# A change to a kernel

A Trainium2 kernel in raw Bass. Each change is traced through the code before it is run; then its result is given, and at the end why.

## The kernel

This version passes the check below. Parts that the changes do not touch are left out, as marked.

~~~python
from contextlib import ExitStack
import concourse.bass as bass
from concourse import mybir
ALU = mybir.AluOpType
ACT = mybir.ActivationFunctionType
AX_X = mybir.AxisListType.X
F32 = mybir.dt.float32
F32R = mybir.dt.float32r
BF16 = mybir.dt.bfloat16
F16 = mybir.dt.float16
I32 = mybir.dt.int32
I16 = mybir.dt.int16
P = 128
D = 1024
HID = 512
# ... lines 16 to 18 left out
T = -(-N // P)
NP = T * P
KT = D // P
WT_TILES = KT
WIN = 32
QW = P // WIN
WINDOWS = T * QW
CHUNKS = 5
# ... lines 27 to 31 left out
HT = T // 2
BANK = 512
GRP = 2
# ... lines 35 to 37 left out
TANH_LEAD = 3
# ... lines 39 to 41 left out
KIB = 1024
def build_program(nc, x, src, dst, edge_weight, w1, b1, gate_w, gate_b, bias1, w2, b2, w3, att, out):
# ... lines 44 to 46 left out
    R_Y = base
    R_W = R_Y + 80 * KIB
    R_C = R_W + 64 * KIB
    R_X = R_C + T * NP * 2
    R_S = R_X + 32 * KIB
    places = [R_S]
    def at(name, shape, dtype, offset):
        return nc.alloc_sbuf_tensor_at(name, shape, dtype, offset=offset)
# ... lines 55 to 62 left out
    def sem(name):
        return ctx.enter_context(nc.semaphore(name))
    def sems(name, n):
        return [sem(f"{name}{i}") for i in range(n)]
    ps = ctx.enter_context(nc.psum_tensor("ps", [P, 8 * BANK], F32))
# ... lines 68 to 73 left out
    xres = [at(f"xres{b}", [P, D], F32, R_X + (8 + 4 * b) * KIB) for b in range(2)]
# ... lines 75 to 98 left out
    y_all = at("y_all", [P, T, 2, D], F32R, R_Y + 64 * KIB)
# ... lines 100 to 102 left out
    att_all = at("att_all", [P, 2 * D], F32, R_X + 8 * KIB)
# ... lines 104 to 114 left out
    countT = at("countT", [P, T, NP], I16, R_C)
    count = at("count", [P, T, NP], I16, R_C)
    o = [R_W]
    def build(name, shape, dtype):
        size = 4 if dtype in (F32, I32) else 2
        for n in shape[1:]:
            size *= n
        offset = o[0]
# ... lines 123 to 129 stand in the diff
    count_f = [build(f"count_f{b}", [P, NP], F32) for b in range(2)]
    count_row = [build(f"count_row{b}", [P, NP], I16) for b in range(2)]
    weight_row = [build(f"weight_row{b}", [P, D], F32) for b in range(2)]
    ends_raw = [build(f"ends_raw{b}", [P, 2, QW * CHUNKS], I32) for b in range(2)]
    ends = [build(f"ends{b}", [P, 2, QW * CHUNKS], F32) for b in range(2)]
    ew = [build(f"ew{b}", [P, QW * CHUNKS], F32) for b in range(2)]
    ew_rest = [build(f"ew_rest{b}", [P, 2, QW * CHUNKS], F32) for b in range(2)]
    ew_part = [build(f"ew_part{b}", [P, 3, QW * CHUNKS], BF16) for b in range(2)]
# ... lines 138 to 143 left out
    zeros = small("zeros", [P, P], BF16)
# ... lines 145 to 151 left out
    dis = small("dis", [P, 2, T], F32)
# ... lines 153 to 164 left out
    rden = small("rden", [P, GRP, 2], F32)
    row_all = small("row_all", [P, D], F32)
# ... lines 167 to 172 left out
    xin_landed = sems("xin_landed", 2)
# ... lines 174 to 178 left out
    h_transposed = sems("h_transposed", 2)
    hT_hi_ready = sem("hT_hi_ready")
    hT_lo_ready = sem("hT_lo_ready")
    product_ready = sems("product_ready", 2)
    product_read = sems("product_read", 2)
    w_landed = sems("w_landed", 4)
    w_hi_ready = sem("w_hi_ready")
    w_lo_ready = sem("w_lo_ready")
    res_landed = sems("res_landed", 2)
    res_added = sem("res_added")
    stored = sems("stored", 2)
# ... lines 190 to 196 left out
    dense = [Dense(n) for n in range(4)]
# ... lines 198 to 203 left out
    ends_landed = sems("ends_landed", 2)
    ends_ready = sem("ends_ready")
    sel_ready = sem("sel_ready")
# ... lines 207 to 213 stand in the diff
    count_transposed = sems("count_transposed", 2)
    countT_ready = sem("countT_ready")
    count_row_ready = sem("count_row_ready")
    count_stored = sems("count_stored", 2)
    weights_stored = sems("weights_stored", 2)
# ... lines 219 to 228 left out
    gen_countT_ready = sem("gen_countT_ready")
    gen_row_ready = sem("gen_row_ready")
    gen_stored = sem("gen_stored")
# ... lines 232 to 237 stand in the diff
    gates_ready = sem("gates_ready")
    u_spread = sem("u_spread")
    g_hi_ready = sem("g_hi_ready")
# ... lines 241 to 245 left out
    mask_used = sems("mask_used", SLOTS)
    sum_ready = sem("sum_ready")
    sum_read = sem("sum_read")
    half_landed = sems("half_landed", 4)
    half_added = sem("half_added")
    half_stored = sems("half_stored", 2)
# ... lines 252 to 254 left out
    cnt_used = sems("cnt_used", SLOTS)
# ... lines 256 to 259 left out
    agg_read = sem("agg_read")
    agg_chain = sem("agg_chain")
    agg_landed = sems("agg_landed", 2)
    agg_stored = sems("agg_stored", 2)
# ... lines 264 to 287 left out
    gat_landed = sems("gat_landed", 2)
    gat_added = sem("gat_added")
    gat_stored = sems("gat_stored", 2)
# ... lines 291 to 293 left out
    NHALF = [1, 2, 2, 2]
    W_RAW = [w1_raw, wt_raw, w_raw, w_raw]
# ... lines 296 to 302 stand in the diff
        for k in ks:
            if k % 2 == 0:
                act.wait_ge(w_landed[k // 2], 16 * (d.n + 1))
            nc.scalar.activation(W_HI[d.n][:, k, :], W_RAW[d.n][:, k, :], ACT.Copy).then_inc(w_hi_ready, 1)
    def split_dve(dve, d, ks):
        for k in ks:
            dve.wait_ge(w_hi_ready, KT * d.n + k + 1)
            nc.vector.tensor_tensor(W_LO[d.n][:, k, :], W_RAW[d.n][:, k, :], W_HI[d.n][:, k, :].bitcast(F32),
                                    ALU.subtract).then_inc(w_lo_ready, 1)
    def stats_dve(dve, d, i, b):
        t = 2 * i + b
        dve.wait_ge(xin_landed[b], 16 * d.pairs(i + 1))
        for half in range(2):
            nc.vector.bn_stats(stats[b][:, half, :], xin[b][:, half * 512:(half + 1) * 512]).then_inc(ln_chain, 1)
        settled(dve, ln_chain, LN_STEPS * d.tiles(t) + 2)
        nc.vector.bn_aggr(mv[b][:, :], stats[b][:, :, :].rearrange("p a s -> p (a s)")).then_inc(ln_chain, 1)
        dve.wait_ge(ln_chain, LN_STEPS * d.tiles(t) + 3)
        nc.vector.tensor_scalar(ln[b][:, 0:1], mv[b][:, 1:2], EPS_LN, None, ALU.add).then_inc(var_ready, 1)
    def scale_dve(dve, d, i, b):
        t = 2 * i + b
        ve, root, r0, q, c, scale = (ln[b][:, j:j + 1] for j in range(6))
        dve.wait_ge(root_ready, d.tiles(t + 1))
        nc.vector.reciprocal(r0, root).then_inc(ln_chain, 1)
        dve.wait_ge(ln_chain, LN_STEPS * d.tiles(t) + 4)
        nc.vector.scalar_tensor_tensor(q, r0, r0, ve, ALU.mult, ALU.mult).then_inc(ln_chain, 1)
        dve.wait_ge(ln_chain, LN_STEPS * d.tiles(t) + 5)
        nc.vector.tensor_scalar(c, q, -0.5, 1.5, ALU.mult, ALU.add).then_inc(ln_chain, 1)
        dve.wait_ge(ln_chain, LN_STEPS * d.tiles(t) + 6)
        nc.vector.tensor_tensor(scale, r0, c, ALU.mult).then_inc(ln_chain, 1)
        dve.wait_ge(ln_chain, LN_STEPS * d.tiles(t) + 7)
        nc.vector.tensor_scalar(q, mv[b][:, 0:1], scale, -1.0, ALU.mult, ALU.mult).then_inc(scale_ready, 1)
    def root_act(act, d, i, b):
        act.wait_ge(var_ready, d.tiles(2 * i + b + 1))
        nc.scalar.activation(ln[b][:, 1:2], ln[b][:, 0:1], ACT.Sqrt).then_inc(root_ready, 1)
    def h_act(act, d, i, b):
        act.wait_ge(scale_ready, d.tiles(2 * i + b + 1))
        nc.scalar.activation(xin[b][:, :], xin[b][:, :], ACT.Relu, bias=ln[b][:, 3:4],
                             scale=ln[b][:, 5:6]).then_inc(h_ready, 1)
# ... lines 341 to 358 left out
    def product_pe(pe, d, i, b, first, transpose_next):
        t = 2 * i + b
        hi, lo = W_HI[d.n], W_LO[d.n]
        pe.wait_ge(hT_lo_ready, d.tiles(t + 1))
        pe.wait_ge(product_read[b], d.pairs(i))
        for k in range(KT):
            if k == KT // 2 and transpose_next is not None:
                transpose_next()
            if first:
                pe.wait_ge(w_lo_ready, KT * d.n + k + 1)
# ... lines 369 to 375 stand in the diff
        last.then_inc(product_ready[b], 1)
    def dense_pe(pe, d, nxt=None, free=None, late=None, aside=None):
        if d.n == 0:
            transpose_pe(pe, d, 0, 0)
        if free is not None:
            free(0)
        product_pe(pe, d, 0, 0, True, lambda: transpose_pe(pe, d, 0, 1))
        if free is not None:
            free(1)
        product_pe(pe, d, 0, 1, False, lambda: transpose_pe(pe, d, 1, 0))
        begin = 1
        if aside is not None:
            product_pe(pe, d, 1, 0, False, lambda: transpose_pe(pe, d, 1, 1))
            product_pe(pe, d, 1, 1, False, lambda: (transpose_pe(pe, d, 2, 0), aside()))
            begin = 2
        with pe.Fori(begin, HT - 1) as i:
            product_pe(pe, d, i, 0, False, lambda: transpose_pe(pe, d, i, 1))
            product_pe(pe, d, i, 1, False, lambda: transpose_pe(pe, d, i + 1, 0))
        product_pe(pe, d, HT - 1, 0, False, lambda: transpose_pe(pe, d, HT - 1, 1))
        product_pe(pe, d, HT - 1, 1, False, late if nxt is None else lambda: transpose_pe(pe, nxt, 0, 0))
    def dense_dve(dve, d, finish, nxt=None, late=None, asides=None):
# ... lines 397 to 404 left out
        def two_tiles(i, behind=(None, None)):
# ... lines 406 to 417 left out
        with dve.Fori(begin, HT - 1) as i:
            two_tiles(i)
        if nxt is not None:
            stats_dve(dve, nxt, 0, 0)
# ... lines 422 to 430 stand in the diff
        if late is not None:
            late()
        finish(HT - 1, 1)
    def dense_act(act, d, finish, nxt=None, late=None):
        if d.n == 0:
            root_act(act, d, 0, 0)
            h_act(act, d, 0, 0)
# ... lines 438 to 441 left out
        with act.Fori(0, HT - 1) as i:
            for b in range(2):
                root_act(act, d, i + 1, b)
                transposed_act(act, d, i + b, 1 - b)
                h_act(act, d, i + 1, b)
                finish(i, b)
        if nxt is not None:
            root_act(act, nxt, 0, 0)
# ... lines 450 to 459 stand in the diff
        if late is not None:
            late()
# ... lines 462 to 472 left out
    def _(sp):
# ... lines 474 to 484 left out
        def load_edges(i, b):
            for j in range(QW):
                start = sp.value_load(starts[0:1, bass.ds(QW * (2 * i + b) + j, 1)], min_val=0, max_val=E - CAP)
                cols = slice(j * CHUNKS, (j + 1) * CHUNKS)
                for to, of in ((ends_raw[b][:, 0, cols], src), (ends_raw[b][:, 1, cols], dst), (ew[b][:, cols], edge_weight)):
                    sp.dma_start(to, of[bass.ds(start, CAP)].rearrange("(p c) -> p c", c=CHUNKS)).then_inc(ends_landed[b], 16)
# ... lines 491 to 497 left out
        for b in range(2):
            sp.wait_ge(product_read[b], d.pairs(HT))
# ... lines 500 to 539 left out
        sp.dma_start(row_all[:, :], bias1.partition_broadcast(P)).then_inc(bias1_landed, 16)
# ... lines 541 to 552 left out
        sp.dma_start(row_all[:, :], b2.partition_broadcast(P)).then_inc(b2_landed, 16)
# ... lines 554 to 557 left out
        with sp.Fori(0, HT) as i:
# ... lines 559 to 562 left out
            sp.wait_ge(agg_read, 2 * GRP + T)
            sp.dma_start(count[:, bass.ds(2 * i, 2), :], count_dram[bass.ds(2 * i * P, 2 * P), :].rearrange("(t p) s -> p t s", p=P)
                         ).then_inc(count_landed, 16)
        def load3(i, b):
            sp.dma_start(xres[b][:, :], x3_dram[rows(2 * i + b), :]).then_inc(gat_landed[b], 16)
        def store3(i, b):
            settled(sp, gat_added, 2 * i + b + 1)
            sp.dma_start(out[rows(2 * i + b), :], xres[b][:, :]).then_inc(gat_stored[b], 16)
# ... lines 571 to 579 left out
        for half in range(2):
            sp.wait_ge(gat_added, T + half)
            cols = slice(half * HID, (half + 1) * HID)
            sp.dma_start(out[(T - 1) * P:N, cols], xres[1][0:N - (T - 1) * P, cols]).then_inc(gat_stored[1], 16)
        sp.wait_ge(gat_stored[1], 16 * (HT + 1))
    @block.gpsimd
    def _(pool):
        nc.gpsimd.memset(ones[:, :], 1.0).then_inc(consts_done, 1)
        nc.gpsimd.memset(zeros[:, :], 0.0).then_inc(consts_done, 1)
# ... lines 589 to 599 left out
        nc.gpsimd.tensor_copy(iota_h[:, :], iota_f[:, :]).then_inc(iota_done, 1)
        d = dense[0]
        def first_half(i, b, n):
            if not isinstance(i, int) or i > 0:
                settled(pool, stored[b], 16 * d.pairs(i))
            pool.dma_start(xres[b][0:n, 0:HID], x[bass.ds((2 * i + b) * P, n), 0:HID]).then_inc(res_landed[b], 16)
            settled(pool, res_landed[b], 16 * d.pairs(i + 1))
            settled(pool, product_read[b], d.pairs(i + 1))
            nc.gpsimd.tensor_tensor(xres[b][:, 0:HID], xres[b][:, 0:HID], g[:, bass.ds(2 * i + b, 1), :].rearrange("p a n -> p (a n)"),
                                    ALU.add).then_inc(res_added, 1)
            settled(pool, res_added, d.tiles(2 * i + b + 1))
            pool.dma_start(x1_dram[rows(2 * i + b), 0:HID], xres[b][:, 0:HID]).then_inc(stored[b], 16)
# ... lines 612 to 671 left out
        half = [xres[c % 2][:, c // 2 * HID:(c // 2 + 1) * HID] for c in range(4)]
        def load_half(t):
            n = min(P, N - t * P)
            pool.dma_start(half[t % 4][0:n, :], x[t * P:t * P + n, HID:D]).then_inc(half_landed[t % 4], 16)
# ... lines 676 to 679 left out
        for t in range(T):
            pool.wait_ge(half_landed[t % 4], 16 * (t // 4 + 1))
            pool.wait_ge(sum_read, T * (GATES - 1) + t + 1)
            nc.gpsimd.tensor_tensor(half[t % 4], half[t % 4], g[:, t, :], ALU.add).then_inc(half_added, 1)
            pool.wait_ge(half_added, t + 1)
            pool.dma_start(x1_dram[t * P:(t + 1) * P, HID:D], half[t % 4]).then_inc(half_stored[t % 2], 16)
# ... lines 686 to 689 left out
        def load1(i, b):
            pool.dma_start(xres[b][:, :], x1_dram[rows(2 * i + b), :]).then_inc(res_landed[b], 16)
        def store1(i, b):
            t = 2 * i + b
            settled(pool, product_read[b], d.pairs(i + 1))
            nc.gpsimd.tensor_tensor(xres[b][:, :], xres[b][:, :], row_all[:, :], ALU.add).then_inc(res_added, 1)
            settled(pool, res_added, d.tiles(t + 1))
            pool.dma_start(x2_dram[rows(t), :], xres[b][:, :]).then_inc(stored[b], 16)
# ... lines 698 to 708 left out
        def load2(i, b):
            pool.dma_start(xres[b][:, :], x2_dram[rows(2 * i + b), :]).then_inc(agg_landed[b], 16)
        def store2(i, b):
            settled(pool, agg_read, 2 * GRP + 2 * i + b + 1)
            pool.dma_start(x3_dram[rows(2 * i + b), :], xres[b][:, :]).then_inc(agg_stored[b], 16)
# ... lines 714 to 722 left out
        pool.dma_start(att_all[:, :], att.rearrange("a n -> (a n)").partition_broadcast(P)).then_inc(att_landed, 16)
        def sum_e(grp, s, first):
# ... lines 725 to 730 left out
            elif s < T - 1:
                nc.gpsimd.tensor_tensor(e_part[:, :], e_part[:, :], att_e[s][:, :], ALU.add).then_inc(e_summed, 1)
            else:
                if not first:
                    settled(pool, gat_ready, GRP * grp)
                nc.gpsimd.tensor_tensor(e_sum[:, :], e_part[:, :], att_e[s][:, :], ALU.add).then_inc(e_summed, 1)
# ... lines 737 to 741 left out
    COUNTS = ps[:, 0:NP]
    WEIGHTS = ps[:, 3 * BANK:3 * BANK + D]
    COUNT_T = ps[:, 5 * BANK:5 * BANK + NP]
    BLOCKS = [(0, BANK), (BANK, 2 * BANK), (2 * BANK, NP)]
    SUMS = [ps[:, k * BANK:(k + 1) * BANK] for k in range(HT)]
    U_ALL = ps[:, HT * BANK:HT * BANK + HALF]
# ... lines 748 to 773 stand in the diff
            nc.scalar.activation(countT[:, :, bass.ds(a * P, P)], COUNT_T.rearrange("p (s n) -> p s n", n=P),
                                 ACT.Copy).then_inc(countT_ready, 1)
        take_rows(0, 0, True)
        take_rows(0, 1, True)
        with act.Fori(1, WT_TILES // 2) as i:
# ... lines 779 to 784 left out
        with act.If(whole == 0):
# ... lines 786 to 790 left out
            with act.Fori(0, T) as a:
                act.wait_ge(gen_summed, a + 1)
                act.wait_ge(gen_stored, 32 * a + 1)
                nc.scalar.activation(count_f[0][:, :], COUNTS, ACT.Copy,
                                     accum_out=deg[:, bass.ds(a, 1)]).then_inc(gen_copied, 1)
                nc.scalar.activation(weight_row[0][:, :], WEIGHTS, ACT.Copy).then_inc(gen_copied, 1)
                act.wait_ge(gen_transposed, a + 1)
                nc.scalar.activation(countT[:, :, bass.ds(a * P, P)], COUNT_T.rearrange("p (s n) -> p s n", n=P),
                                     ACT.Copy).then_inc(gen_countT_ready, 1)
            act.wait_ge(gen_countT_ready, T + 1)
# ... lines 801 to 806 stand in the diff
        def tanh(q, r, h, s):
            k = s % SLOTS
# ... lines 809 to 813 left out
            nc.scalar.activation(mask[k][:, :], U_ALL, ACT.Tanh, bias=v[:, s:s + 1]).then_inc(tanh_ready, 1)
# ... lines 815 to 818 left out
        def half_act(q, r, h, split, last=False):
            for s in range(T):
# ... lines 821 to 824 left out
                if s < T - TANH_LEAD:
                    tanh(q, r, h, s + TANH_LEAD)
                elif not last:
                    tanh(q + 1, r + h, 1 - h, s + TANH_LEAD - T)
                if isinstance(q, int) and q == 0 and s + 2 < T:
                    g_split(s + 2)
# ... lines 831 to 840 stand in the diff
                    t = s - HT
                    act.wait_ge(sum_read, HT * q - HT + t + 1)
# ... lines 843 to 848 left out
        for b in range(2):
            act.wait_ge(product_ready[b], dense[0].pairs(HT))
            act.wait_ge(product_read[b], dense[0].pairs(HT))
# ... lines 852 to 857 left out
        with act.Fori(0, GATES - 1) as r:
# ... lines 859 to 862 left out
        dense_act(act, dense[1], lambda i, b: None, dense[2])
        def y_act(d, i, b):
# ... lines 865 to 874 stand in the diff
            act.wait_ge(cnt_used[s % SLOTS], 2 * grp + s // SLOTS)
            nc.scalar.activation(cnt2[s % SLOTS][:, :], countT[:, s, bass.ds(grp * GC, GC)],
# ... lines 877 to 901 left out
        def gat_take(m, j, cols=ALL, first=True):
            act.wait_ge(gat_ready, m + 1)
            if first:
                nc.scalar.activation(rden[:, j, 0:1], DEN[j][:, 0:1], ACT.Copy).then_inc(den_taken, 1)
            nc.scalar.activation(gat_sums[j][:, cols], AGG[j][:, cols], ACT.Copy).then_inc(gat_read, 1)
        def elu_act(m, j, cols=ALL):
            act.wait_ge(gat_neg_ready, m + 1)
            nc.scalar.activation(elu_neg[j][:, cols], elu_neg[j][:, cols], ACT.Exp).then_inc(gat_exp_ready, 1)
            nc.scalar.activation(gat_sums[j][:, cols], gat_sums[j][:, cols], ACT.Relu,
                                 scale=rden[:, j, 1:2]).then_inc(gat_pos_ready, 1)
# ... lines 912 to 927 left out
        def attention_start():
            act.wait_ge(al_spread, 1)
            nc.scalar.activation(al_all[:, 0:AL_FIRST * P], TRANSPOSED, ACT.Copy).then_inc(al_all_ready, 1)
# ... lines 931 to 939 left out
        for half in range(2):
            cols = slice(half * HID, (half + 1) * HID)
            gat_take(T - 1 + half, 1, cols, half == 0)
            elu_act(T - 1 + half, 1, cols)
    @block.vector
    def _(dve):
        dve.wait_ge(consts_done, 4)
        d0 = dense[0]
# ... lines 948 to 958 stand in the diff
                sel[b][:, 0, :, :].rearrange("p (j c) i -> p j c i", c=CHUNKS),
# ... lines 960 to 974 stand in the diff
            cols = slice(quarter * n, (quarter + 1) * n)
            dve.wait_ge(firsts_done, 1)
# ... lines 977 to 980 left out
        def window_starts():
            dve.wait_ge(below_summed, 1)
            nc.vector.tensor_reduce(below_n[0:1, :], ps[0:1, 0:DG * WINDOWS].rearrange("p (c w) -> p w c", w=WINDOWS), AX_X,
                                    ALU.add).then_inc(below_chain, 1)
            dve.wait_ge(below_chain, 1)
            nc.vector.tensor_scalar(starts[0:1, :], below_n[0:1, :], float(E - CAP), None, ALU.min).then_inc(starts_ready, 1)
        def first_selections():
            dve.wait_ge(iota_done, 2)
            select(0, 0)
            onehots(0, 0, None, range(2))
# ... lines 991 to 1001 stand in the diff
            nc.vector.tensor_tensor_reduce(gate_scratch[:, :], g[:, t, :], gw[:, 0:HID], 1.0, 0.0, ALU.mult, ALU.add,
                                           u[:, t:t + 1]).then_inc(u_ready, 1)
            dve.wait_ge(u_ready, count + 1)
            nc.vector.tensor_tensor_reduce(gate_scratch[:, :], g[:, t, :], gw[:, HID:2 * HID], 1.0, gb_col[:, 0:1], ALU.mult, ALU.add,
                                           v[:, t:t + 1]).then_inc(gates_ready, 1)
        def g_rest(t, done):
            dve.wait_ge(g_hi_ready, done + 1)
            nc.vector.scalar_tensor_tensor(g_lo[:, t, :], g[:, t, :], dis[:, 0, t:t + 1], g_hi[:, t, :].bitcast(F32),
                                           ALU.mult, ALU.subtract).then_inc(g_lo_ready, 1)
# ... lines 1011 to 1018 stand in the diff
        nc.vector.tensor_scalar(complete[:, :], ps[:, 0:1], float(E), None, ALU.is_equal).then_inc(complete_ready, 1)
        dve.wait_ge(complete_ready, 1)
        whole = dve.value_load(complete[0:1, 0:1], min_val=0, max_val=1)
        with dve.If(whole == 0):
            dsel = sel[0][:, :, :, :].rearrange("p k a i -> p k (a i)").rearrange("p k (c m) -> p k c m", m=P)
            STEPS = 8
            with dve.Fori(0, T) as a:
                with dve.Fori(0, GENERAL_CHUNKS) as c:
# ... lines 1027 to 1029 left out
                    nc.vector.tensor_copy(ends[0][0:EP, :, 0:CHUNKS], ends_raw[0][0:EP, :, 0:CHUNKS]).then_inc(gen_chain, 1)
# ... lines 1031 to 1059 left out
        nc.vector.tensor_scalar(norm[:, 1, :], deg[:, :], 1.0, None, ALU.add).then_inc(norm_chain, 1)
        dve.wait_ge(norm_root_ready, 1)
        nc.vector.reciprocal(dis[:, :, :], norm_root[:, :, :]).then_inc(norm_chain, 1)
        dve.wait_ge(norm_chain, 3)
        nc.vector.tensor_tensor(norm_step[:, :, :], dis[:, :, :], dis[:, :, :], ALU.mult).then_inc(norm_chain, 1)
        dve.wait_ge(norm_chain, 4)
        nc.vector.tensor_tensor(norm_step[:, :, :], norm_step[:, :, :], norm[:, :, :], ALU.mult).then_inc(norm_chain, 1)
        dve.wait_ge(norm_chain, 5)
        nc.vector.tensor_scalar(norm_step[:, :, :], norm_step[:, :, :], -0.5, 1.5, ALU.mult, ALU.add).then_inc(norm_chain, 1)
        dve.wait_ge(norm_chain, 6)
        nc.vector.tensor_tensor(dis[:, :, :], dis[:, :, :], norm_step[:, :, :], ALU.mult).then_inc(dis_ready, 1)
        dve.wait_ge(dis_ready, 1)
        def mask_of(q, h, s):
            k = s % SLOTS
            dve.wait_ge(tanh_ready, T * q + s + 1)
            nc.vector.tensor_tensor(mask[k][:, :], mask[k][:, :], countT[:, s, h * HALF:(h + 1) * HALF], ALU.mult).then_inc(mask_ready, 1)
# ... lines 1076 to 1079 left out
        def take_sums(q, h):
            for dd in range(HT):
# ... lines 1082 to 1086 left out
                nc.vector.scalar_tensor_tensor(g[:, t, :], SUMS[dd], dis[:, 0, t:t + 1], g[:, t, :],
                                               ALU.mult, ALU.add).then_inc(sum_read, 1)
        def half_dve(q, h, nxt, last=False):
            if nxt is not None:
                dve.wait_ge(gw_landed, 16 * (nxt + 1))
                if h == 1:
                    nc.vector.tensor_copy(gb_col[:, :], gb[:, bass.ds(nxt, 1)]).then_inc(gb_chain, 1)
            for s in range(T):
                if s < T - 2:
                    mask_of(q, h, s + 2)
                elif not last:
                    mask_of(q + 1, 1 - h, s + 2 - T)
                mask_rest(q, s)
# ... lines 1100 to 1109 stand in the diff
                    if s < HT:
                        gates(s + HT, s + HT)
                    if s + 2 < T:
                        g_rest(s + 2, s + 2)
                if nxt is None:
                    continue
                if 1 <= s < 1 + HT:
                    t = s - 1 + (HT if h == 0 else 0)
                    if s == 1:
                        dve.wait_ge(sum_read, HT * q)
                        dve.wait_ge(gb_chain, nxt + 1)
# ... lines 1121 to 1131 left out
        with dve.Fori(0, GATES - 1) as r:
# ... lines 1133 to 1135 left out
        transposed_dve(dve, dense[1], 0, 0)
        take_sums(2 * GATES - 1, 1)
        d1 = dense[1]
# ... lines 1139 to 1145 stand in the diff
        dense_dve(dve, d1, residual, dense[2])
        d2 = dense[2]
# ... lines 1148 to 1154 stand in the diff
        def gcn_out(grp, j):
            t = GRP * grp + j
            sums = AGG2[grp % 2][j]
# ... lines 1158 to 1161 left out
            nc.vector.scalar_tensor_tensor(sums, sums, dis[:, 1, t:t + 1], row_all[:, :], ALU.mult, ALU.add).then_inc(agg_chain, 1)
            dve.wait_ge(agg_chain, t + 1)
            dve.wait_ge(agg_landed[j], 16 * (grp + 1))
            nc.vector.scalar_tensor_tensor(xres[j][:, :], sums, 0.0, xres[j][:, :], ALU.max, ALU.add).then_inc(agg_read, 1)
# ... lines 1166 to 1176 left out
        dve.sem_inc(agg_read, 2 * GRP)
        for grp in range(GROUPS):
            if grp == 2:
                split_dve(dve, dense[3], range(KT))
            if grp == GROUPS - 1:
                for b in range(2):
                    stats_dve(dve, dense[3], 0, b)
                    scale_dve(dve, dense[3], 0, b)
                transposed_dve(dve, dense[3], 0, 0)
            low_counts(grp)
            for j in range(GRP):
                gcn_out(grp, j)
        d3 = dense[3]
# ... lines 1190 to 1201 stand in the diff
            nc.vector.tensor_copy(al[:, bass.ds(t, 1)], al_col[b][:, 0:1]).then_inc(al_copied, 1)
            nc.vector.tensor_copy(ar[:, bass.ds(t, 1)], al_col[b][:, 1:2]).then_inc(al_ready, 1)
        def logits(grp, s):
            if not isinstance(grp, int) or grp > 0:
                dve.wait_ge(att_used, T * (grp - 1) + s + 1)
            nc.vector.tensor_scalar(att_e[s][:, :], al_all[:, bass.ds(grp * GC, GC)], ar[:, s:s + 1], None, ALU.add).then_inc(logit_ready, 1)
            dve.wait_ge(logit_ready, T * grp + s + 1)
            nc.vector.scalar_tensor_tensor(att_e[s][:, :], att_e[s][:, :], SLOPE, att_e[s][:, :], ALU.mult, ALU.max).then_inc(leaky_ready, 1)
        def att_of(grp, s):
            dve.wait_ge(exp_ready, T * grp + s + 1)
            nc.vector.tensor_tensor(att_e[s][:, :], att_e[s][:, :], count[:, s, bass.ds(grp * GC, GC)], ALU.mult).then_inc(att_e_ready, 1)
# ... lines 1213 to 1218 left out
        def elu_start(m, j, cols=ALL, first=True):
            if first:
                dve.wait_ge(den_taken, m + 1)
                nc.vector.tensor_scalar(rden[:, j, 0:1], rden[:, j, 0:1], EPS_GAT, None, ALU.add).then_inc(gat_chain, 1)
                dve.wait_ge(gat_chain, GAT_STEPS * m + 1)
                nc.vector.reciprocal(rden[:, j, 1:2], rden[:, j, 0:1]).then_inc(gat_chain, 1)
# ... lines 1225 to 1228 left out
        def elu_end(m, grp, j, cols=ALL):
# ... lines 1230 to 1235 left out
            nc.vector.tensor_tensor(xres[j][:, cols], elu_neg[j][:, cols], gat_sums[j][:, cols], ALU.add).then_inc(gat_added, 1)
# ... lines 1237 to 1254 left out
        def attention_start():
            dve.wait_ge(al_ready, AL_FIRST)
# ... lines 1257 to 1263 left out
        dense_dve(dve, d3, scores, late=attention_start)
# ... lines 1265 to 1271 left out
        for half in range(2):
# ... lines 1273 to 1276 left out
    def _(pe):
# ... lines 1278 to 1284 left out
        dense_pe(pe, dense[0], aside=sum_below)
        for b in range(2):
            pe.wait_ge(product_read[b], dense[0].pairs(HT))
        def rows_pe(i, b, weights):
            a = 2 * i + b
# ... lines 1290 to 1301 stand in the diff
                    if c == 0:
                        pe.wait_ge(weights_copied, a)
                    for lo, hi in BLOCKS[:2]:
# ... lines 1305 to 1313 stand in the diff
                last = nc.tensor.transpose(COUNT_T[:, s * P:(s + 1) * P], count_f[b][:, s * P:(s + 1) * P], ident[:, :])
            last.then_inc(count_transposed[b], 1)
        rows_pe(0, 0, True)
        rows_pe(0, 1, True)
        with pe.Fori(1, WT_TILES // 2) as i:
# ... lines 1319 to 1323 left out
        nc.tensor.matmul(ps[:, 0:1], ones[:, :], captured[:, :], start=True, stop=True).then_inc(captured_summed, 1)
# ... lines 1325 to 1396 left out
        dense_pe(pe, dense[1], dense[2], lambda b: pe.wait_ge(sum_read, T * GATES - 1 + b))
# ... lines 1398 to 1411 left out
        def gcn_pe(grp, sums):
            for s in range(T):
# ... lines 1414 to 1418 left out
                pe.wait_ge(product_read[s % 2], dense[2].pairs(s // 2 + 1))
                pe.wait_ge(cnt_ready, T * grp + s + 1)
                for j in range(GRP):
                    if s == 0:
                        pe.wait_ge(agg_read, GRP * grp + j + 1)
                        pe.wait_ge(product_read[0], dense[2].pairs(HT))
                    left = cnt2[k][:, j * P:(j + 1) * P]
# ... lines 1426 to 1432 left out
        with pe.Fori(0, GROUPS // 2) as i:
# ... lines 1434 to 1436 left out
        def spread_al(tiles):
            pe.wait_ge(al_copied, tiles[-1] + 1)
            for t in tiles:
# ... lines 1440 to 1446 stand in the diff
                for n in ns:
                    for right in rights:
                        last = nc.tensor.matmul(AGG[j][:, n * BANK:(n + 1) * BANK], left, right[:, n * BANK:(n + 1) * BANK],
                                                start=(s == 0 and len(rights) == 2 and right is y_hi[s]),
# ... lines 1451 to 1454 left out
        def gat_pe(grp, first):
            for s in range(T):
                if first:
                    pe.wait_ge(product_read[s % 2], dense[3].pairs(s // 2 + 1))
# ... lines 1459 to 1462 left out
                for j in range(GRP):
                    if s == 0 and not first:
                        pe.wait_ge(gat_read, GRP * grp - GRP + j + 1)
# ... lines 1466 to 1473 left out
        for s in range(T):
            pe.wait_ge(att_lo_ready, T * (GROUPS - 1) + s + 1)
            if s == 0:
                pe.wait_ge(gat_read, T - GRP)
# ... lines 1478 to 1501 left out
~~~

## The check

Each version is built for the chip and then run in the instruction-level simulator with its race detector on. The run must end, and the outputs must be finite and agree with the reference within bounds. A version can fail by a data race, a semaphore race, a deadlock, NaN or inf, wrong values, a read of memory that it has not written, or a refusal by the build. The simulator fills memory that was never written with NaN and refuses most reads of bytes that still belong to an earlier tile.

## Change 1, to the kernel above

~~~diff
--- before.py
+++ after.py
@@ -123,7 +123,9 @@
         o[0] += -(-size // 32) * 32
         assert o[0] <= R_C, name
         return at(name, shape, dtype, offset)
-    onehot = [[build(f"onehot{r}_{j}", [P, NP], BF16) for j in range(QW)] for r in range(2)]
+    onehot = [[build(f"onehot{c}_{j}", [P, NP], BF16) for j in range(QW)] for c in range(2)]
+    onehot += [[at(f"onehot{c}_{j}", [P, NP], BF16, R_Y + 20 * KIB + ((c - 2) * QW + j) * NP * 2) for j in range(QW)]
+               for c in range(2, CHUNKS)]
     sel = [build(f"sel{b}", [P, 4, QW * CHUNKS, WIN], BF16) for b in range(2)]
     iota_f = build("iota_f", [P, NP], F32)
     iota_h = build("iota_h", [P, NP], F16)
@@ -207,7 +209,7 @@
     parts_chain = sem("parts_chain")
     wsel_ready = sem("wsel_ready")
     onehot_ready = sem("onehot_ready")
-    onehot_used = sems("onehot_used", 2)
+    onehot_used = sems("onehot_used", CHUNKS)
     counts_ready = sem("counts_ready")
     counts_copied = sem("counts_copied")
     weights_copied = sem("weights_copied")
@@ -232,6 +234,7 @@
     built = sem("built")
     norm_chain = sem("norm_chain")
     norm_root_ready = sem("norm_root_ready")
+    tanh_idle = sem("tanh_idle")
     dis_ready = sem("dis_ready")
     gw_landed = sem("gw_landed")
     u_ready = sem("u_ready")
@@ -296,7 +299,8 @@
     W_HI = [w1_hi, wt_hi, w_hi, w_hi]
     W_LO = [w1_lo, wt_lo, w_lo, w_lo]
     TRANSPOSED = ps[:, 6 * BANK:8 * BANK]
-    PRODUCT = [ps[:, (2 + 2 * b) * BANK:(4 + 2 * b) * BANK] for b in range(2)]
+    PRODUCTS = [ps[:, (2 + 2 * b) * BANK:(4 + 2 * b) * BANK] for b in range(2)]
+    PRODUCT = [PRODUCTS, PRODUCTS, PRODUCTS, PRODUCTS[::-1]]
     def rows(t):
         return bass.ds(t * P, P)
     def split_act(act, d, ks):
@@ -369,7 +373,7 @@
             for left, rights in ((hT_hi[b], (hi, lo)), (hT_lo[b], (hi,))):
                 for half in range(NHALF[d.n]):
                     for right in rights:
-                        last = nc.tensor.matmul(PRODUCT[b][:, half * BANK:(half + 1) * BANK], left[:, k, :],
+                        last = nc.tensor.matmul(PRODUCT[d.n][b][:, half * BANK:(half + 1) * BANK], left[:, k, :],
                                                 right[:, k, half * BANK:(half + 1) * BANK],
                                                 start=(k == 0 and left is hT_hi[b] and right is hi),
                                                 stop=(k == KT - 1 and left is hT_lo[b]))
@@ -422,9 +426,10 @@
         transposed_dve(dve, d, HT - 1, 1)
         if nxt is not None:
             scale_dve(dve, nxt, 0, 0)
+            split_dve(dve, nxt, range(KT // 2))
         finish(HT - 1, 0)
         if nxt is not None:
-            split_dve(dve, nxt, range(KT))
+            split_dve(dve, nxt, range(KT // 2, KT))
             stats_dve(dve, nxt, 0, 1)
             transposed_dve(dve, nxt, 0, 0)
             scale_dve(dve, nxt, 0, 1)
@@ -450,10 +455,11 @@
         transposed_act(act, d, HT - 1, 1)
         if nxt is not None:
             h_act(act, nxt, 0, 0)
+            act.wait_ge(half_added, T)
+            split_act(act, nxt, range(KT // 2))
         finish(HT - 1, 0)
         if nxt is not None:
-            act.wait_ge(half_added, T)
-            split_act(act, nxt, range(KT))
+            split_act(act, nxt, range(KT // 2, KT))
             root_act(act, nxt, 0, 1)
             transposed_act(act, nxt, 0, 0)
             h_act(act, nxt, 0, 1)
@@ -748,26 +754,23 @@
     AGG2 = [[ps[:, (4 * c + 2 * j) * BANK:(4 * c + 2 * j + 2) * BANK] for j in range(GRP)] for c in range(2)]
     AL_FIRST = T - 2
     EARLY = 2
-    AGG = [ps[:, 2 * j * BANK:(2 * j + 2) * BANK] for j in range(GRP)]
-    DEN = [ps[:, (4 + j) * BANK:(4 + j) * BANK + 2] for j in range(GRP)]
-    def use_of(m):
-        return m % 2, m // 2
+    AGG = [ps[:, 4 * j * BANK:(4 * j + 2) * BANK] for j in range(GRP)]
+    DEN = [ps[:, (2 + j) * BANK:(2 + j) * BANK + 2] for j in range(GRP)]
     @block.scalar
     def _(act):
         dense_act(act, dense[0], lambda i, b: None)
         def take_rows(i, b, weights):
             a = 2 * i + b
-            ring, use = use_of(CHUNKS * b + CHUNKS - 1)
             act.wait_ge(count_transposed[b], i)
             act.wait_ge(count_row_ready, 2 * i)
             if weights:
                 act.wait_ge(counts_ready, a + 1)
             else:
-                act.wait_ge(onehot_used[ring], CHUNKS * i + use + 1)
+                act.wait_ge(onehot_used[CHUNKS - 1], a + 1)
             nc.scalar.activation(count_f[b][:, :], COUNTS, ACT.Copy,
                                  accum_out=deg[:, bass.ds(a, 1)]).then_inc(counts_copied, 1)
             if weights:
-                act.wait_ge(onehot_used[ring], CHUNKS * i + use + 1)
+                act.wait_ge(onehot_used[CHUNKS - 1], a + 1)
                 act.wait_ge(weights_stored[b], 16 * i)
                 nc.scalar.activation(weight_row[b][:, :], WEIGHTS, ACT.Copy).then_inc(weights_copied, 1)
             act.wait_ge(count_transposed[b], i + 1)
@@ -801,6 +804,7 @@
         act.sem_inc(built, 1)
         act.wait_ge(norm_chain, 2)
         nc.scalar.activation(norm_root[:, :, :], norm[:, :, :], ACT.Sqrt).then_inc(norm_root_ready, 1)
+        nc.scalar.activation(rden[:, 0, 0:1], zeros[:, 0:1], ACT.Tanh).then_inc(tanh_idle, 1)
         def g_split(t):
             nc.scalar.activation(g_hi[:, t, :], g[:, t, :], ACT.Identity,
                                  scale=dis[:, 0, t:t + 1]).then_inc(g_hi_ready, 1)
@@ -831,10 +835,11 @@
                 if last:
                     if s >= T - KT:
                         split_act(act, dense[1], [s - (T - KT)])
-                    if s in (HT, HT + 2):
-                        root_act(act, dense[1], 0, (s - HT) // 2)
-                    if s in (HT + 1, HT + 3):
-                        h_act(act, dense[1], 0, (s - HT) // 2)
+                    if s == T - TANH_LEAD:
+                        root_act(act, dense[1], 0, 0)
+                        root_act(act, dense[1], 0, 1)
+                    if s >= T - TANH_LEAD + 1:
+                        h_act(act, dense[1], 0, s - (T - TANH_LEAD + 1))
                 if not split:
                     continue
                 if h == 1 and s >= HT:
@@ -865,10 +870,10 @@
             t = 2 * i + b
             act.wait_ge(product_ready[b], d.pairs(i + 1))
             if d.n == 2:
-                nc.scalar.activation(y_all[:, bass.ds(t, 1), 0, :].rearrange("p a n -> p (a n)"), PRODUCT[b], ACT.Identity,
+                nc.scalar.activation(y_all[:, bass.ds(t, 1), 0, :].rearrange("p a n -> p (a n)"), PRODUCT[d.n][b], ACT.Identity,
                                      scale=dis[:, 1, bass.ds(t, 1)]).then_inc(y_hi_ready, 1)
             else:
-                nc.scalar.activation(y_all[:, bass.ds(t, 1), 0, :].rearrange("p a n -> p (a n)"), PRODUCT[b],
+                nc.scalar.activation(y_all[:, bass.ds(t, 1), 0, :].rearrange("p a n -> p (a n)"), PRODUCT[d.n][b],
                                      ACT.Copy).then_inc(y_hi_ready, 1)
         dense_act(act, dense[2], lambda i, b: y_act(dense[2], i, b))
         def counts_act(grp, s):
@@ -948,11 +953,13 @@
         def x1(i, b):
             dve.wait_ge(consts_landed, 32)
             dve.wait_ge(product_ready[b], d0.pairs(i + 1))
-            nc.vector.tensor_tensor(g[:, bass.ds(2 * i + b, 1), :].rearrange("p a n -> p (a n)"), PRODUCT[b][:, 0:HID],
+            nc.vector.tensor_tensor(g[:, bass.ds(2 * i + b, 1), :].rearrange("p a n -> p (a n)"), PRODUCT[0][b][:, 0:HID],
                                     b1_all[:, :], ALU.add).then_inc(product_read[b], 1)
         def select(i, b):
             a = 2 * i + b
             dve.wait_ge(ends_landed[b], 16 * 3 * QW * (i + 1))
+            if not isinstance(i, int) or i > 0:
+                dve.wait_ge(onehot_used[CHUNKS - 1], a - 1)
             nc.vector.tensor_copy(ends[b][:, :, :], ends_raw[b][:, :, :]).then_inc(ends_ready, 1)
             dve.wait_ge(ends_ready, a + 1)
             nc.vector.tensor_tensor(
@@ -960,15 +967,16 @@
                 ends[b][:, 1, :].rearrange("p (j c) -> p j c", c=CHUNKS).unsqueeze(3).to_broadcast([P, QW, CHUNKS, WIN]),
                 iota_f[:, bass.ds(a * P, P)].rearrange("p (j i) -> p j i", i=WIN).unsqueeze(2).to_broadcast([P, QW, CHUNKS, WIN]),
                 ALU.is_equal).then_inc(sel_ready, 1)
-        def onehots(i, b, nxt, chunks=range(CHUNKS)):
+        def onehots(i, b, nxt, chunks=range(CHUNKS), behind=None):
             for c in chunks:
-                r, n = use_of(CHUNKS * b + c)
-                dve.wait_ge(onehot_used[r], CHUNKS * i + n)
+                dve.wait_ge(onehot_used[c], 2 * i + b)
                 for j in range(QW):
-                    last = nc.vector.tensor_scalar(onehot[r][j][:, :], iota_h[:, :], ends[b][:, 0, j * CHUNKS + c:j * CHUNKS + c + 1],
+                    last = nc.vector.tensor_scalar(onehot[c][j][:, :], iota_h[:, :], ends[b][:, 0, j * CHUNKS + c:j * CHUNKS + c + 1],
                                                    None, ALU.is_equal)
                 last.then_inc(onehot_ready, 1)
-                if c == 2 and nxt is not None:
+                if behind is not None:
+                    behind(c)
+                if c == CHUNKS - 1 and nxt is not None:
                     select(*nxt)
         def edges_below(quarter):
             n = EC // 4
@@ -991,11 +999,9 @@
         dense_dve(dve, d0, x1, asides=[lambda q=q: edges_below(q) for q in range(4)] + [window_starts], late=first_selections)
         onehots(0, 0, (0, 1), range(2, CHUNKS))
         onehots(0, 1, (1, 0))
-        with dve.Fori(1, HT - 1) as i:
+        with dve.Fori(1, HT - 2) as i:
             onehots(i, 0, (i, 1))
             onehots(i, 1, (i + 1, 0))
-        onehots(HT - 1, 0, (HT - 1, 1))
-        onehots(HT - 1, 1, None)
         def gates(t, count):
             if not isinstance(count, int) or count > 0:
                 dve.wait_ge(gates_ready, count)
@@ -1011,8 +1017,10 @@
         dve.wait_ge(gw_landed, 16)
         nc.vector.tensor_copy(gb_col[:, :], gb[:, 0:1]).then_inc(gb_chain, 1)
         dve.wait_ge(gb_chain, 1)
-        for t in range(HT):
-            gates(t, t)
+        onehots(HT - 2, 0, (HT - 2, 1), behind=lambda c: gates(c, c))
+        onehots(HT - 2, 1, (HT - 1, 0))
+        onehots(HT - 1, 0, (HT - 1, 1))
+        onehots(HT - 1, 1, None)
         dve.wait_ge(counts_copied, T)
         nc.vector.reduce_sum(captured[:, :], deg[:, :], AX_X).then_inc(captured_ready, 1)
         dve.wait_ge(captured_summed, 1)
@@ -1100,10 +1108,10 @@
                 if last:
                     if s >= T - KT:
                         split_dve(dve, dense[1], [s - (T - KT)])
-                    if s in (HT, HT + 2):
-                        stats_dve(dve, dense[1], 0, (s - HT) // 2)
-                    if s in (HT + 1, HT + 3):
-                        scale_dve(dve, dense[1], 0, (s - HT) // 2)
+                    if s in (HT, HT + 1):
+                        stats_dve(dve, dense[1], 0, s - HT)
+                    if s in (T - TANH_LEAD, T - TANH_LEAD + 1):
+                        scale_dve(dve, dense[1], 0, s - (T - TANH_LEAD))
                 if s == 0 and not (isinstance(q, int) and q == 0):
                     take_sums(q - 1, 1 - h)
                 if isinstance(q, int) and q == 0:
@@ -1139,7 +1147,7 @@
         def residual(i, b):
             dve.wait_ge(res_landed[b], 16 * d1.pairs(i + 1))
             dve.wait_ge(product_ready[b], d1.pairs(i + 1))
-            nc.vector.tensor_tensor(xres[b][:, :], PRODUCT[b], xres[b][:, :], ALU.add).then_inc(product_read[b], 1)
+            nc.vector.tensor_tensor(xres[b][:, :], PRODUCT[1][b], xres[b][:, :], ALU.add).then_inc(product_read[b], 1)
         for t in range(T):
             nc.vector.tensor_tensor(countT[:, t, t * P:(t + 1) * P], countT[:, t, t * P:(t + 1) * P], ident[:, :],
                                     ALU.add).then_inc(loops_added, 1)
@@ -1148,7 +1156,7 @@
         def y_rest(i, b):
             t = 2 * i + b
             dve.wait_ge(y_hi_ready, t + 1)
-            nc.vector.scalar_tensor_tensor(y_all[:, bass.ds(t, 1), 1, :].rearrange("p a n -> p (a n)"), PRODUCT[b], dis[:, 1, bass.ds(t, 1)],
+            nc.vector.scalar_tensor_tensor(y_all[:, bass.ds(t, 1), 1, :].rearrange("p a n -> p (a n)"), PRODUCT[2][b], dis[:, 1, bass.ds(t, 1)],
                                            y_all[:, bass.ds(t, 1), 0, :].rearrange("p a n -> p (a n)").bitcast(F32),
                                            ALU.mult, ALU.subtract).then_inc(product_read[b], 1)
         dense_dve(dve, d2, y_rest)
@@ -1190,12 +1198,12 @@
         def scores(i, b):
             t = 2 * i + b
             dve.wait_ge(y_hi_ready, T + t + 1)
-            nc.vector.tensor_tensor_reduce(row_all[:, :], PRODUCT[b], att_all[:, 0:D], 1.0, 0.0, ALU.mult, ALU.add,
+            nc.vector.tensor_tensor_reduce(row_all[:, :], PRODUCT[3][b], att_all[:, 0:D], 1.0, 0.0, ALU.mult, ALU.add,
                                            al_col[b][:, 0:1]).then_inc(al_chain, 1)
             dve.wait_ge(al_chain, 2 * t + 1)
-            nc.vector.tensor_tensor_reduce(row_all[:, :], PRODUCT[b], att_all[:, D:2 * D], 1.0, 0.0, ALU.mult, ALU.add,
+            nc.vector.tensor_tensor_reduce(row_all[:, :], PRODUCT[3][b], att_all[:, D:2 * D], 1.0, 0.0, ALU.mult, ALU.add,
                                            al_col[b][:, 1:2]).then_inc(al_chain, 1)
-            nc.vector.tensor_tensor(y_all[:, bass.ds(t, 1), 1, :].rearrange("p a n -> p (a n)"), PRODUCT[b],
+            nc.vector.tensor_tensor(y_all[:, bass.ds(t, 1), 1, :].rearrange("p a n -> p (a n)"), PRODUCT[3][b],
                                     y_all[:, bass.ds(t, 1), 0, :].rearrange("p a n -> p (a n)").bitcast(F32),
                                     ALU.subtract).then_inc(product_read[b], 1)
             dve.wait_ge(al_chain, 2 * t + 2)
@@ -1290,12 +1298,11 @@
             pe.wait_ge(wsel_ready, a + 1)
             pe.wait_ge(counts_copied, a)
             for c in range(CHUNKS):
-                r, n = use_of(CHUNKS * b + c)
                 pe.wait_ge(onehot_ready, CHUNKS * a + c + 1)
                 for lo, hi in BLOCKS:
                     for j in range(QW):
                         last = nc.tensor.matmul(COUNTS[j * WIN:(j + 1) * WIN, lo:hi], sel[b][:, 0, j * CHUNKS + c, :],
-                                                onehot[r][j][:, lo:hi], start=(c == 0), stop=(c == CHUNKS - 1))
+                                                onehot[c][j][:, lo:hi], start=(c == 0), stop=(c == CHUNKS - 1))
                 if weights:
                     if c == CHUNKS - 1:
                         last.then_inc(counts_ready, 1)
@@ -1305,9 +1312,9 @@
                         for k in range(3):
                             for j in range(QW):
                                 last = nc.tensor.matmul(WEIGHTS[j * WIN:(j + 1) * WIN, lo:hi], sel[b][:, 1 + k, j * CHUNKS + c, :],
-                                                        onehot[r][j][:, lo:hi], start=(c == 0 and k == 0),
+                                                        onehot[c][j][:, lo:hi], start=(c == 0 and k == 0),
                                                         stop=(c == CHUNKS - 1 and k == 2))
-                last.then_inc(onehot_used[r], 1)
+                last.then_inc(onehot_used[c], 1)
             pe.wait_ge(counts_copied, a + 1)
             pe.wait_ge(countT_ready, a)
             for s in range(T):
@@ -1440,7 +1447,7 @@
                 last = nc.tensor.matmul(TRANSPOSED[:, (t - tiles[0]) * P:(t - tiles[0] + 1) * P],
                                         al[:, t:t + 1].to_broadcast([P, P]), ident[:, :], start=True, stop=True)
             last.then_inc(al_spread, 1)
-        dense_pe(pe, dense[3], free=lambda b: pe.wait_ge(agg_read, 2 * GRP + T), late=lambda: spread_al(range(AL_FIRST)))
+        dense_pe(pe, dense[3], free=lambda b: pe.wait_ge(agg_read, 2 * GRP + T - GRP * (1 - b)), late=lambda: spread_al(range(AL_FIRST)))
         def gat_step(s, j, ns):
             cols = slice(j * P, (j + 1) * P)
             for left, rights in ((att_hi[s][:, cols], (y_hi[s], y_lo[s])), (att_lo[s][:, cols], (y_hi[s],))):
~~~

### Trace

1. The diff, hunk by hunk.
 - `onehot` grows from 2 rings to CHUNKS = 5; rings 2 to 4 sit at R_Y + 20 KiB.
 - `onehot_used` gets 5 semaphores.
 - `tanh_idle` is new.
 - `PRODUCT` becomes a list per dense layer, swapped for layer 3.
 - `split_dve` and `split_act` of the next layer are cut in two around `finish(HT - 1, 0)`.
 - `AGG` and `DEN` move banks; `use_of` goes.
 - `take_rows` waits on `onehot_used[CHUNKS - 1]`.
 - A Tanh on `zeros` writes `rden`.
 - In the last half of the gates, `root_act` and `h_act` move to other values of s; `stats_dve` and `scale_dve` do too.
 - `select` gets a wait; `onehots` gets `behind` and selects after the last chunk; the row loop stops at HT - 2 and `gates` moves in.
 - `rows_pe` indexes by c.
 - `free` of dense[3] waits for a lower count when b = 0.

2. Sizes. COUNTS needs three banks, and `al_all[:, 0:AL_FIRST * P]` taken from the two banks of TRANSPOSED fits AL_FIRST = 8. So T = 10, HT = 5, NP = 1280, and T - KT = 2. Twelve onehots of 2560 bytes are 30 KiB, R_Y + 20 to 50 KiB. What else lies there is in lines left out. The first write to rings 2 to 4 is `onehots(0, 0, (0, 1), range(2, CHUNKS))`, after `dense_dve(dve, d0, ...)`, whose final `finish` waited on the last `product_ready`. Products of dense 0 have ended by then.

3. Do the onehot counts hold? Row a adds one to each `onehot_used[c]`. Before row a, DVE waits for `2 * i + b` = a, so row a - 1 has been read. For a = 0, 1, 9 the waits are 0, 1, 9. `take_rows` waits for a + 1 on chunk 4, the last matmul of row a. `select` for a = 2 waits for 1, meaning row 0, the previous user of `sel[0]`, is done; for a = 9 it waits for 8, row 7. At that point all onehots of row a - 1 have been issued, so PE can reach row a - 2's end. No cycle there.

4. Are all rows made? Rows 0 and 1 first, Fori(1, 3) gives rows 2 to 5, then rows 6 to 9 are written out. `behind=lambda c: gates(c, c)` gives gates 0 to 4, the old `range(HT)`. The wait on `gw_landed` now stands before rows 6 to 9; where SP issues that load is left out, so this stays undecided.

5. Do the PSUM swaps collide? PRODUCT[3][0] is banks 4-5 and PRODUCT[3][1] banks 2-3. AGG[0] is 0-1, AGG[1] 4-5, DEN banks 2 and 3. Before, PRODUCT[0] shared AGG[1]'s banks and PRODUCT[1] the DEN banks; the same pairing holds now, so the waits that covered it before still cover it. At the start of dense 3, `free(0)` waits for `agg_read` of 4 + 8 = 12: groups 0 to 3 read. Group 3 is odd and held banks 4-7, so banks 4-5 are free. `free(1)` waits for 14, and group 4 held banks 0-3. Closed by those counts.

6. The idle Tanh: `zeros` is written by the Pool memset, which adds to `consts_done`; DVE waits `consts_done` of 4 at its start, and ACT follows DVE through `norm_chain`. `rden` is rewritten by `gat_take` on ACT before DVE reads it. The operand is an SBUF column, legal for ScalarE.

7. The split halves, for d1 with next d2: ACT splits k = 0..3 after `h_act(act, nxt, 0, 0)`, and DVE waits `w_hi_ready` for them before `finish(HT - 1, 0)`. On ACT `finish` is empty for d1. The load of w for d2 is in lines left out.

8. Last half, ACT side. Tanh for s + 3 ends at s = 6. At s = 7 two `root_act` calls wait for `var_ready` of tiles 0 and 1; `h_act` stands at s = 8 and 9. DVE side: `stats_dve` b = 0 at s = 5, b = 1 at s = 6; `scale_dve` b = 0 at s = 7, b = 1 at s = 8. Before, the DVE order was stats 0, scale 0, stats 1, scale 1 at s = 5, 6, 7, 8. Does any shared counter assume the old order?

9. `ln_chain` is shared by both tiles. `stats_dve` adds two with `bn_stats` and one with `bn_aggr`; its last op adds to `var_ready`. `scale_dve` adds one each with the reciprocal, q, c and scale, four in all; its last op adds to `scale_ready`. That makes 7 a tile, and its final wait is `+ 7`, so LN_STEPS is 7 for the old sequence to work.

10. By hand, with B = 7 * `d.tiles(0)` on entry.
 - s = 5, b = 0: two `bn_stats` bring B + 2; `settled(dve, ln_chain, ... + 2)` asks B + 2, met. `bn_aggr` brings B + 3, and the wait `+ 3` is met. `var_ready` gets its increment.
 - s = 6, b = 1: `d.tiles(1)` is one more, so the base is B + 7. Two `bn_stats` bring B + 5. `settled` asks 7 + 2 = B + 9. The counter stands at B + 5.

11. Can anything else add the missing four? They come from `scale_dve` of tile 0, which now stands at s = 7 on the same DVE queue, behind this wait. ACT's `root_act` only adds to `root_ready`. If `settled`, whose body is left out, did not block, `dve.wait_ge(ln_chain, LN_STEPS * d.tiles(t) + 3)` would ask B + 10 with B + 6 reached, and it blocks just the same. No printed line on another engine increments `ln_chain`.

12. The other interleavings show the rule: at `grp == GROUPS - 1` the code runs `stats_dve` and then `scale_dve` for each b, and in `dense_dve` `scale_dve(dve, nxt, 0, 0)` comes before `stats_dve(dve, nxt, 0, 1)`. Only the changed half runs two stats in a row.

13. Consequence: DVE stops at s = 6 of the last half. ACT stops at s = 7 in `root_act(act, dense[1], 0, 1)`, waiting for a `var_ready` that cannot come; PE and Pool run dry behind them.

14. Weighing: the unseen placement of R_Y and the loads leave small doubts, but the `ln_chain` shortfall is a plain count and holds on every schedule. The forecast is a hang in the last gate half.

Verdict before the run: it deadlocks (chance of passing: 3 in 100).

### Result

The version deadlocked.

~~~text
DeadlockException: Deadlock detected!
simulate(): machine quiescent with 48 timeline(s) still parked — deadlock:
  core 0 I-1316: parked on SemWait { wait: SyncWait { sync_type: semaphore, id: 193, ant_name: Some("sum_read"), wait_mode: sem_ge_imm, wait_value: Some(36), wait_reg: None }, receive_overhead_ns: 35 }
  core 0 I-2178: parked on SemWait { wait: SyncWait { sync_type: semaphore, id: 108, ant_name: Some("var_ready"), wait_mode: sem_ge_imm, wait_value: Some(12), wait_reg: None }, receive_overhead_ns: 8 }
  core 0 I-3878: parked on SemWait { wait: SyncWait { sync_type: semaphore, id: 107, ant_name: Some("ln_chain"), wait_mode: sem_ge_imm, wait_value: Some(79), wait_reg: None }, receive_overhead_ns: 11 }
  core 0 I-653: parked on SemWait { wait: SyncWait { sync_type: semaphore, id: 191, ant_name: Some("mask_used4"), wait_mode: sem_ge_imm, wait_value: Some(16), wait_reg: None }, receive_overhead_ns: 0 }
[cut]
~~~

## Trying a fix

Step 10 found this fault. With dense 0 having left ten tiles, its B is 70, so B + 9 is the 79 awaited on `ln_chain`; `root_act(act, dense[1], 0, 1)` awaits `var_ready` 12. The second `stats_dve` must follow `scale_dve` of tile 0.

~~~diff
--- before.py
+++ after.py
@@ -1109,8 +1109,10 @@
                     if s >= T - KT:
                         split_dve(dve, dense[1], [s - (T - KT)])
-                    if s in (HT, HT + 1):
-                        stats_dve(dve, dense[1], 0, s - HT)
+                    if s == HT:
+                        stats_dve(dve, dense[1], 0, 0)
                     if s in (T - TANH_LEAD, T - TANH_LEAD + 1):
                         scale_dve(dve, dense[1], 0, s - (T - TANH_LEAD))
+                    if s == T - TANH_LEAD:
+                        stats_dve(dve, dense[1], 0, 1)
                 if s == 0 and not (isinstance(q, int) and q == 0):
                     take_sums(q - 1, 1 - h)
~~~

At s = 7 DVE scales tile 0, then takes tile 1's statistics, so `ln_chain` goes 73, 77, 79, 80 and meets its waits. ACT issues root 0 before it waits for `var_ready` 12, so no cycle forms, and both roots still follow the last Tanh. The main risk is a second fault in code not yet reached: the early splits, the swapped products, the lower `free(0)` count or the moved AGG and DEN banks. Their printed counts hold. Chance of passing: 77 in 100.

The patched version passed the check.

The pass confirms that tile 1's statistics wait for nothing queued behind them, and that ACT's two roots can stay together at s = 7. The patch cures the fault and gives up only the statistics of tile 1 at s = 6. "must follow" holds for the targets as written; recounted targets could have kept both statistics first. The other hunks passed only together, so none is proven alone, and the patched version was not run on a chip.

## Why change 1 failed

The rule comes from the code: a wait cannot be met by increments queued behind it on the same engine, when no other engine adds to that semaphore. The kernel's own s = 5, 6, 7, 8 order protected these lines, because every target assumes that one tile's seven steps are issued before the next tile's begin. A chip would hang too: the Trainium skill's page on debugging hangs names unsatisfiable semaphore waits as a cause.

The trace in hindsight. Steps 9 to 11 decided it, and the run confirms their sum and the second `root_act` of step 13. Step 2 inferred T = 10 from the printed sizes, as N is left out; the awaited value agrees with `d.tiles(1)` = 11. Step 4's `gw_landed` order and step 7's load of w rested on left-out lines; the patched version's pass leaves both without a fault in the simulator, as it does the memory that step 2 could not identify. The body of `settled` was also left out, and step 11 rightly showed that the next wait blocks in any case.

To carry over. When calls that share one counted semaphore are reordered on a single engine's queue, recount each wait's target against the increments issued before it in the new order.
